# A change to a kernel

A Trainium2 kernel in raw Bass for eight cores. Each change is traced through the code before it is run; then its result is given, and at the end why.

## The inputs

From the reference program:

~~~python
kernel_name = 'mk_recurrent_d1_jaxref_1024_42da5b'
def setup_inputs(seed: int = 0):
    np.random.seed(seed)
    _w = jnp.asarray
    def _L0_attn_setup():
        import jax, jax.numpy as jnp
        import numpy as np
        DIM_IN, DIM_OUT, DIM_INNER = (1024, 1024, 512)
        key = jax.random.key(seed)
        k1, k2, k3, k4 = jax.random.split(key, 4)
        x = jax.random.normal(k1, (4, 2048, DIM_IN), dtype=jnp.float32)
        w_qkv = jax.random.uniform(k2, (DIM_INNER * 3, DIM_IN), dtype=jnp.float32, minval=-1.0, maxval=1.0) / np.sqrt(DIM_IN)
        w_out = jax.random.uniform(k3, (DIM_OUT, DIM_INNER), dtype=jnp.float32, minval=-1.0, maxval=1.0) / np.sqrt(DIM_INNER)
        b_out = jax.random.uniform(k4, (DIM_OUT,), dtype=jnp.float32, minval=-1.0, maxval=1.0) / np.sqrt(DIM_INNER)
        return {'x': x, 'w_qkv': w_qkv, 'w_out': w_out, 'b_out': b_out}
    _L0_attn_in = _L0_attn_setup()
    def _L0_ffn_setup():
        import jax, jax.numpy as jnp
        import numpy as np
        DIM = 1024
        HIDDEN = 3072
        SCALE = 1.0 / 127.0
        def _dequant(w_int, dtype):
            return w_int.astype(dtype) * jnp.asarray(SCALE, dtype)
        key = jax.random.key(seed)
        k_x, k_g, k_u, k_d = jax.random.split(key, 4)
        x = jax.random.normal(k_x, (4, 2048, DIM), dtype=jnp.float32)
        w_gate = jax.random.randint(k_g, (HIDDEN, DIM), -127, 128, dtype=jnp.int32)
        w_up = jax.random.randint(k_u, (HIDDEN, DIM), -127, 128, dtype=jnp.int32)
        w_down = jax.random.randint(k_d, (DIM, HIDDEN), -127, 128, dtype=jnp.int32)
        return {'x': x, 'w_gate': w_gate, 'w_up': w_up, 'w_down': w_down}
    _L0_ffn_in = _L0_ffn_setup()
    _d = {
        "L0_attn_x": _L0_attn_in["x"],
        "L0_attn_w_qkv": _L0_attn_in["w_qkv"],
        "L0_attn_w_out": _L0_attn_in["w_out"],
        "L0_attn_b_out": _L0_attn_in["b_out"],
        "L0_ffn_w_gate": _L0_ffn_in["w_gate"],
        "L0_ffn_w_up": _L0_ffn_in["w_up"],
        "L0_ffn_w_down": _L0_ffn_in["w_down"],
    }
    _x0 = _d["L0_attn_x"]
    _d["L0_attn_x"] = jax.random.normal(jax.random.fold_in(jax.random.key(seed), 1), (8, 2048, 1024), dtype=_x0.dtype)
    del _x0
    return _d
~~~

## The kernel

This version passes the check below. Parts that the changes do not touch are left out, as marked.

~~~python
import math
import contextlib
import numpy as np
import concourse.bass as bass
import concourse.mybir as mybir
import concourse.bass_utils as _bu
from concourse.bass_utils import run_bass_kernel_spmd
F32 = mybir.dt.float32
FP16 = mybir.dt.float16
I32 = mybir.dt.int32
AF = mybir.ActivationFunctionType
ALU = mybir.AluOpType
AX = mybir.AxisListType
T = 2048
D = 1024
DQ = 512
HID = 3072
NT = T // 128
KD = D // 128
KQ = DQ // 128
EPS = 1e-5
C_ATT = 1.0 / math.sqrt(DQ)
C127 = 1.0 / 127.0
C127SQ = 1.0 / (127.0 * 127.0)
NEG = -1.0e30
SA = 64.0
SP = 16.0
SG = 1.0 / 16.0
SD = 64.0
SH = 1.0 / 512.0
ENGINES = ("sy", "gp", "te", "ve", "se")
A11, A12, A22, S1, S2, S3, S4 = range(7)
LEFT = {1: A11, 2: A12, 3: S4, 4: A22, 5: S1, 6: S2, 7: S3}
B11, B12, B21, B22 = range(4)
T1, T2, T3, N4 = range(4)
RIGHT = {1: ("b", B11), 2: ("b", B21), 3: ("b", B22), 4: ("t", N4),
         5: ("t", T1), 6: ("t", T2), 7: ("t", T3)}
NTB = 4
NCELL = 6
CELL_STEPS = [("g", 1), ("g", 6), ("g", 5), ("u", 1), ("u", 6), ("u", 5), ("g", 2),
              ("g", 3), ("g", 7), ("u", 2), ("u", 3), ("u", 7), ("g", 4), ("u", 4)]
DOWN_STEPS = [1, 6, 5, 7, 3, 4, 2]
NSLOT = NCELL * len(CELL_STEPS) + NCELL * len(DOWN_STEPS)
NGRP = NSLOT // 2
RING = 11
class Queues:
    def __init__(self):
        self.ops = {e: [] for e in ENGINES}
        self.cnt = {}
        self.seen = {e: {} for e in ENGINES}
    def sem(self, name):
        self.cnt[name] = 0
    def wait(self, eng, *toks):
        for tok in toks:
            if tok is None:
                continue
            sem, val = tok
            assert 0 < val <= self.cnt[sem], (eng, tok, self.cnt[sem])
            if self.seen[eng].get(sem, 0) < val:
                self.seen[eng][sem] = val
                self.ops[eng].append(("w", sem, val))
    def op(self, eng, fn, inc=True):
        sem = {"te": "pe", "ve": "ve", "se": "se", "gp": "gp"}[eng]
        self.ops[eng].append(("c", fn, sem if inc else None, 1))
        if not inc:
            return None
        self.cnt[sem] += 1
        return (sem, self.cnt[sem])
    def dma(self, eng, out, in_, sem):
        self.ops[eng].append(("c", lambda e: e.dma_start(out=out, in_=in_), sem, 16))
        self.cnt[sem] += 16
        return (sem, self.cnt[sem])
    def tok(self, sem):
        return (sem, self.cnt[sem])
def build_program():
    nc = bass.Bass("TRN2", target_bir_lowering=False)
    x_d = nc.dram_tensor("x", [T, D], F32, kind="ExternalInput")
    wqkvT_d = nc.dram_tensor("wqkvT", [D, 3 * DQ], F32, kind="ExternalInput")
    woutT_d = nc.dram_tensor("woutT", [DQ, D], F32, kind="ExternalInput")
    brow_d = nc.dram_tensor("brow", [1, D], F32, kind="ExternalInput")
    wprep_d = nc.dram_tensor("wprep", [3 * NCELL, 128, 4, 1024], I32, kind="ExternalInput")
    ident_d = nc.dram_tensor("ident", [128, 128], F32, kind="ExternalInput")
    mask_d = nc.dram_tensor("mask", [128, 128], F32, kind="ExternalInput")
    out_d = nc.dram_tensor("out", [T, D], F32, kind="ExternalOutput")
    sscr_d = nc.dram_tensor("sscr", [T, D], F32)
    xs_d = nc.dram_tensor("xs_scr", [8, 128, 2, 7, 4, 128], FP16)
    wst_d = nc.dram_tensor("wst_scr", [128, NSLOT, 1024], FP16)
    off = [16896]
    def place(name, shape, dtype, at=None):
        nbytes = int(np.prod(shape[1:])) * mybir.dt.size(dtype)
        o = off[0] if at is None else at
        o = (o + 31) // 32 * 32
        t = nc.alloc_sbuf_tensor_at(name, list(shape), dtype, offset=o)
        off[0] = max(off[0], o + nbytes)
        assert off[0] <= 229200, (name, off[0])
        return t.ap()
    ident = place("identf", [128, 128], F32)
# ... lines 98 to 102 left out
    st12 = place("st12", [128, 4, 12], F32)
    mv = place("mv", [128, 4, 2], F32)
    stdv = place("stdv", [128, 4], F32)
    inv = place("inv", [128, 4], F32)
    negmi = place("negmi", [128, 4], F32)
# ... lines 108 to 111 left out
    epsb = place("epsb", [128, 1], F32)
    warm = place("warm", [128, 1], F32)
    base = (off[0] + 31) // 32 * 32
    def at(kb):
        return base + int(kb * 1024)
    xnT = (place("xnT_hi", [128, NT, KD, 128], FP16, at=at(0)),
           place("xnT_lo", [128, NT, KD, 128], FP16, at=at(32)))
    qT = (place("qT_hi", [128, KQ, T], FP16, at=at(64)), place("qT_lo", [128, KQ, T], FP16, at=at(80)))
    kT = (place("kT_hi", [128, KQ, T], FP16, at=at(96)), place("kT_lo", [128, KQ, T], FP16, at=at(112)))
    vtk = (place("v_hi", [128, NT, DQ], FP16, at=at(128)), place("v_lo", [128, NT, DQ], FP16, at=at(144)))
    afp = place("a_fp", [128, 4, 512], F32, at=at(96))
    sfp = [place(f"s_fp{i}", [128, 4, 512], F32, at=at(104 + 8 * i)) for i in range(2)]
    ssp = place("s_sp", [128, 2, 4, 512], FP16, at=at(120))
    wvf = place("wvf", [128, KD, DQ], F32, at=at(64))
    wvh = place("wvh", [128, KD, DQ], FP16, at=at(80))
    wvl = place("wvl", [128, KD, DQ], FP16, at=at(88))
    R3 = 160
    xt = [place("xt0", [128, 2, D], F32, at=at(R3)), place("xt1", [128, 2, D], F32, at=at(R3 + 33))]
    xnsc = place("xnsc", [128, 2, D], F32, at=at(R3 + 8))
    pfull = place("pfull", [128, T], F32, at=at(R3))
    pT = (place("pT_hi", [128, NT, 128], FP16, at=at(R3 + 8)),
          place("pT_lo", [128, NT, 128], FP16, at=at(R3 + 12)))
    wqf = place("wqf", [128, 2, KD, 128], F32, at=at(R3 + 16))
    wqh = place("wqh", [128, 2, KD, 128], FP16, at=at(R3 + 24))
    wql = place("wql", [128, 2, KD, 128], FP16, at=at(R3 + 28))
    wo = [[place(f"wo_{n}{hw}", [128, D], FP16, at=at(R3 + o)) for hw, o in enumerate(os)]
# ... lines 138 to 162 left out
    ps = nc.alloc_psum_tensor("ps", [128, 4096], F32).ap()
    psA = ps[:, 0:2048]
    psB = ps[:, 2048:3072]
    psC = ps[:, 3072:4096]
    def bank(b):
        return ps[:, b * 512:(b + 1) * 512]
    k = Queues()
    sems = (["pe", "ve", "se", "gp", "dC", "dC2", "dX0", "dX1", "dX2", "dX3", "dWq0", "dWq1", "dWv0", "dWv1", "dWo", "dS0", "dS1",
             "dP0", "dP1", "dQ0", "dQ1", "dZ0", "dZ1", "dXS", "dE0", "dE1", "dL0", "dL1"]
            + [f"dO{i}" for i in range(8)]
            + [f"rg{i}" for i in range(RING)])
    for s in sems:
        k.sem(s)
    def copy(eng, out, in_, scale=None):
        if eng == "se":
            if scale is None:
                return k.op("se", lambda e: e.activation(out, in_, AF.Copy))
            return k.op("se", lambda e: e.activation(out, in_, AF.Copy, scale=scale))
        return k.op("ve", lambda e: e.tensor_copy(out, in_))
    def tt(out, a, b, op):
        return k.op("ve", lambda e: e.tensor_tensor(out, a, b, op))
    def gp_tt(out, a, b, op):
        return k.op("gp", lambda e: e.tensor_tensor(out, a, b, op))
    def stt(out, a, sc, b, op0, op1):
        return k.op("ve", lambda e: e.scalar_tensor_tensor(out, a, sc, b, op0, op1))
    def mm(out, lhsT, rhs, start, stop, inc=False, shared=False):
        return k.op("te", lambda e: e.matmul(out, lhsT, rhs, start=start, stop=stop,
                                             skip_group_check=shared), inc=inc)
    def mm_group(out, terms):
        n = len(terms)
        tok = None
        for j, (lhsT, rhs) in enumerate(terms):
            tok = mm(out, lhsT, rhs, j == 0, j == n - 1, inc=(j == n - 1))
        return tok
    def three(a, b):
        return [(a[0], b[0]), (a[0], b[1]), (a[1], b[0])]
    x_r = x_d.ap().rearrange("(i p) d -> i p d", p=128)
    wq_r = wqkvT_d.ap().rearrange("(c p) e -> p c e", p=128)
    NP = NT // 2
    x_tok = {}
    ln_used = {}
    wq_tok = [None] * 8
    wsplit = [None] * 8
    wuse = [None] * 8
    def x_load(z):
        for h in range(2):
            if z >= 2:
                k.wait("sy", ln_used[z - 2, h])
            x_tok[z, h] = k.dma("sy", xt[z % 2][:, h], x_r[z + 8 * h], f"dX{2 * (z % 2) + h}")
    def wq_load(mi):
        if mi >= 2:
            k.wait("sy", wsplit[mi - 2])
        wq_tok[mi] = k.dma("sy", wqf[:, mi % 2], wq_r[:, :, mi * 128:(mi + 1) * 128], f"dWq{mi % 2}")
    x_load(0)
    t_const = k.dma("sy", ident, ident_d.ap(), "dC")
    t_wv = [k.dma("sy", wvf[:, 4 * h:4 * h + 4], wq_r[:, 4 * h:4 * h + 4, 1024:1536], f"dWv{h}") for h in range(2)]
    x_load(1)
    k.dma("sy", maskt, mask_d.ap(), "dC2")
    t_rows = k.dma("sy", brow, brow_d.ap(), "dC2")
    wq_load(0)
    wq_load(1)
    t_ones = k.op("ve", lambda e: e.memset(ones1, 1.0))
    t_eps = k.op("ve", lambda e: e.memset(epsb, EPS))
    k.wait("se", t_eps)
    k.op("se", lambda e: e.activation(warm, epsb, AF.Sqrt, bias=epsb))
    def w_split(mi):
        k.wait("ve", wq_tok[mi])
        if mi >= 2:
            k.wait("ve", wuse[mi - 2])
        t = k.op("ve", lambda e: e.tensor_scalar_mul(wqh[:, mi % 2], wqf[:, mi % 2], SA))
        k.wait("ve", t)
        wsplit[mi] = stt(wql[:, mi % 2], wqf[:, mi % 2], SA, wqh[:, mi % 2], ALU.mult, ALU.subtract)
    def wv_split(h):
        c = slice(4 * h, 4 * h + 4)
        if h == 0:
            k.wait("ve", t_wv[h])
            t = k.op("ve", lambda e: e.tensor_scalar_mul(wvh[:, c], wvf[:, c], SA))
        else:
            k.wait("se", t_wv[h])
            t = copy("se", wvh[:, c], wvf[:, c], scale=SA)
        k.wait("ve", t, t_wv[h])
        return stt(wvl[:, c], wvf[:, c], SA, wvh[:, c], ALU.mult, ALU.subtract)
    ln_std = {}
    ln_inv = {}
    def ln_stats(z):
        for h in range(2):
            s = 2 * (z % 2) + h
            src = xt[z % 2][:, h]
            k.wait("ve", x_tok[z, h])
            k.op("ve", lambda e, s=s, src=src: e.bn_stats(st12[:, s, 0:6], src[:, 0:512]))
            t = k.op("ve", lambda e, s=s, src=src: e.bn_stats(st12[:, s, 6:12], src[:, 512:1024]))
            k.wait("ve", t)
            t = k.op("ve", lambda e, s=s: e.bn_aggr(mv[:, s], st12[:, s]))
            k.wait("se", t)
            if z >= 2:
                k.wait("se", ln_inv[z - 2, h])
            ln_std[z, h] = k.op("se", lambda e, s=s: e.activation(stdv[:, s:s + 1], mv[:, s, 1:2], AF.Sqrt, bias=epsb))
    def ln_factors(z):
        for h in range(2):
            s = 2 * (z % 2) + h
            k.wait("ve", ln_std[z, h])
            if z >= 2:
                k.wait("ve", ln_used[z - 2, h])
            t = k.op("ve", lambda e, s=s: e.reciprocal(inv[:, s:s + 1], stdv[:, s:s + 1]))
            k.wait("ve", t)
            ln_inv[z, h] = k.op("ve", lambda e, s=s: e.tensor_scalar(negmi[:, s:s + 1], mv[:, s, 0:1], inv[:, s:s + 1],
                                                                     -1.0, ALU.mult, ALU.mult))
    pe_turn = {}
    def ln_apply(z):
        for h in range(2):
            s = 2 * (z % 2) + h
            k.wait("se", ln_inv[z, h])
            if z:
                k.wait("se", pe_turn[z - 1, h])
            ln_used[z, h] = k.op("se", lambda e, s=s, h=h: e.activation(
                xnsc[:, h], xt[z % 2][:, h], AF.Identity, bias=negmi[:, s:s + 1], scale=inv[:, s:s + 1]))
    ps_free = {0: None, 1: None}
    def turn_pair(z):
        for h in range(2):
            pst = (psC, psB)[h]
            k.wait("te", ln_used[z, h], ps_free[h], t_const)
            for c in range(KD):
                o = pst[:, c * 128:(c + 1) * 128]
                i_ = xnsc[:, h, c * 128:(c + 1) * 128]
                pe_turn[z, h] = k.op("te", lambda e, o=o, i_=i_: e.transpose(o, i_, ident), inc=(c % 4 == 3))
                if c == 3:
                    pe_turn[z, "first"] = pe_turn[z, h]
    xn_ok = {}
    s_tok = {}
    spill = {}
    def evac_act(z):
        for h in range(2):
            for half in range(2):
                cs = slice(4 * half, 4 * half + 4)
                src = (psC, psB)[h][:, half * 512:(half + 1) * 512].rearrange("p (c n) -> p c n", c=4)
                k.wait("se", pe_turn[z, h])
                s_tok[h, half] = copy("se", xnT[0][:, z + 8 * h, cs], src)
    def evac_ve(z):
        for h in range(2):
            for half in range(2):
                cs = slice(4 * half, 4 * half + 4)
                src = (psC, psB)[h][:, half * 512:(half + 1) * 512].rearrange("p (c n) -> p c n", c=4)
                k.wait("ve", s_tok[h, half])
                ps_free[h] = xn_ok[z + 8 * h] = tt(xnT[1][:, z + 8 * h, cs], src, xnT[0][:, z + 8 * h, cs],
                                                   ALU.subtract)
    s4_ok = {}
    shi = {}
    slo = {}
    def sums(z):
        t = []
        for h in range(2):
            k.wait("gp", xn_ok[z + 8 * h], s4_ok.get(z - 1))
            t.append(gp_tt(afp[:, 2 * h:2 * h + 2].rearrange("p a n -> p (a n)"),
                           xnT[0][:, z + 8 * h].rearrange("p c n -> p (c n)"),
                           xnT[1][:, z + 8 * h].rearrange("p c n -> p (c n)"), ALU.add))
        a11, a12, a21, a22 = (afp[:, j] for j in range(4))
        out = sfp[z % 2]
        k.wait("gp", *t, shi.get(z - 2), slo.get(z - 2))
        t1 = gp_tt(out[:, 0], a21, a22, ALU.add)
        gp_tt(out[:, 2], a11, a21, ALU.subtract)
        k.wait("gp", t1)
        t2 = gp_tt(out[:, 1], out[:, 0], a11, ALU.subtract)
        k.wait("gp", t2)
        s4_ok[z] = gp_tt(out[:, 3], a12, out[:, 1], ALU.subtract)
    def sums_split(z):
        k.wait("se", s4_ok[z], spill.get(z - 1))
        shi[z] = copy("se", ssp[:, 0], sfp[z % 2])
        k.wait("gp", shi[z], spill.get(z - 1))
        slo[z] = gp_tt(ssp[:, 1], sfp[z % 2], ssp[:, 0], ALU.subtract)
        for hl in range(2):
            k.wait("sy", xn_ok[z], xn_ok[z + 8], slo[z])
            k.dma("sy", xs_d.ap()[z, :, hl, 0:2], xnT[hl][:, z].rearrange("p (a c) n -> p a c n", a=2), f"dZ{z % 2}")
            k.dma("sy", xs_d.ap()[z, :, hl, 2], xnT[hl][:, z + 8, 4:8], f"dZ{z % 2}")
            spill[z] = k.dma("sy", xs_d.ap()[z, :, hl, 3:7],
                             ssp[:, hl].rearrange("p s (c n) -> p s c n", c=4), f"dZ{z % 2}")
    bank_free = {}
    def v_group(tc, b):
        k.wait("te", xn_ok[tc], *bank_free.get(b, ()))
        terms = []
        for kc in range(KD):
            terms.append((kc, three([xnT[0][:, tc, kc], xnT[1][:, tc, kc]], [wvh[:, kc], wvl[:, kc]])))
        for kc, three_ in terms:
            k.wait("te", wv_ok[kc // 4])
            for q, (a, w) in enumerate(three_):
                fin = kc == KD - 1 and q == 2
                t = mm(bank(b), a, w, kc == 0 and q == 0, fin, inc=fin)
        return t
    def evac_hi(b, t, dst, before=()):
        k.wait("se", t, *before)
        return copy("se", dst[0], bank(b))
    def evac_lo(b, t_hi, dst):
        k.wait("ve", t_hi)
        t = tt(dst[1], bank(b), dst[0], ALU.subtract)
        bank_free[b] = (t,)
        return t
    ln_stats(0)
    ln_factors(0)
    ln_apply(0)
    wv_ok = [wv_split(0)]
    turn_pair(0)
    evac_act(0)
    evac_ve(0)
    wv_ok.append(wv_split(1))
    ln_stats(1)
    sums(0)
    ln_factors(1)
    ln_apply(1)
    x_load(2)
    ln_stats(2)
    ln_factors(2)
    for z in range(1, NP + 1):
        last = z == NP
        if not last and z > 1:
            turn_pair(z)
        vt = []
        for h in range(2):
            b = 2 * (z % 2) + h
            vt.append((b, v_group(z - 1 + 8 * h, b)))
            if z == 1 and h == 0:
                turn_pair(z)
        if not last:
            evac_act(z)
            evac_ve(z)
            sums(z)
        if z + 1 < NP:
            ln_apply(z + 1)
            if z + 2 < NP:
                x_load(z + 2)
        vd = [[vtk[hl][:, z - 1 + 8 * h] for hl in range(2)] for h in range(2)]
        th = evac_hi(*vt[0], vd[0])
        evac_lo(vt[0][0], th, vd[0])
        if 2 < z + 2 < NP:
            ln_stats(z + 2)
        th = evac_hi(*vt[1], vd[1])
        evac_lo(vt[1][0], th, vd[1])
        sums_split(z - 1)
        if 2 < z + 2 < NP:
            ln_factors(z + 2)
        if z == NP - 2:
            w_split(0)
        if z == NP - 1:
            w_split(1)
    NUNIT = 3 * NCELL
    NEARLY = 7
# ... lines 407 to 411 left out
    def prep_load(u):
        if u >= NEARLY:
            k.wait("gp", pe_qkv)
        if u >= 2:
            k.wait("gp", st_tok[u - 2])
        else:
            k.wait("gp", pe_ln)
        ld_tok[u] = k.dma("gp", pb[u % 2 + (2 if u >= NEARLY else 0)], wprep_d.ap()[u], f"dP{u % 2}")
    def prep_slot(u, pr):
        kind, c = u // NCELL, u % NCELL
        if kind == 2:
            return NCELL * len(CELL_STEPS) + NCELL * DOWN_STEPS.index(pr) + c
        return len(CELL_STEPS) * c + CELL_STEPS.index(("gu"[kind], pr))
    def prep_unit(u):
# ... lines 426 to 428 left out
        if early:
            k.wait("ve", st_tok[u - 1] if u else ln_used[NP - 1, 1])
        if u >= NEARLY + 2:
            k.wait("ve", st_tok[u - 2])
# ... lines 433 to 437 left out
        a4 = ve_unit[u] = tt(t_[:, N4], b[:, B21], t_[:, T2], ALU.subtract)
        k.wait("sy", ld_tok[u], a4)
        for pr in range(1, 8):
            where, j = RIGHT[pr]
# ... lines 442 to 458 left out
    def sc_base(i):
        return 1024 if i < 8 and i % 2 else 0
    def scores(i):
        qi = slice(i * 128, (i + 1) * 128)
        ncols = (i + 1) * 128
        for b in range((ncols + 511) // 512):
            nb = min(512, ncols - b * 512)
            kj = slice(b * 512, b * 512 + nb)
            lo = sc_base(i) + b * 512
            k.wait("te", kq_ok[i // 4], *sc_free[lo // 512])
            terms = []
            for kc in range(KQ):
                terms += three([qT[0][:, kc, qi], qT[1][:, kc, qi]], [kT[0][:, kc, kj], kT[1][:, kc, kj]])
            pe_sc[i] = mm_group(ps[:, lo:lo + nb], terms)
    def sc_mask(i):
        lo = sc_base(i) + i * 128
        dg = ps[:, lo:lo + 128]
        k.wait("ve", pe_sc[i])
        ve_mask[i] = tt(dg, dg, maskt, ALU.add)
    def softmax(i):
# ... lines 479 to 484 left out
        t = k.op("ve", lambda e: e.tensor_scalar_mul(negcm, negmax, C_ATT / (SA * SA)))
# ... lines 486 to 490 left out
        if i >= 2:
            k.wait("se", inv_ok[i - 2])
        se_exp[i] = k.op("se", lambda e: e.activation(pfull[:, 0:(i + 1) * 128], row, AF.Exp, bias=negcm,
                                                      scale=C_ATT / (SA * SA), accum_out=rsum[i % 2]))
        for b in range((i + 4) // 4):
            sc_free[sc_base(i) // 512 + b] = (se_exp[i],)
    prep_load(0)
    prep_load(1)
    k.wait("te", t_ones, t_rows, ps_free[1])
    for n in range(2):
        t_b = mm(psB[:, n * 512:(n + 1) * 512], ones1, brow[:, n * 512:(n + 1) * 512], True, True, inc=(n == 1))
    k.wait("se", t_b)
    se_bbc = copy("se", b_bc, psB)
    bank_free[4] = bank_free[5] = (se_bbc,)
    bank_free[6] = bank_free[7] = (ps_free[0],)
    all_ok = (xn_ok[NP - 1], xn_ok[NT - 1])
    k_room = (slo[NP - 1], spill[NP - 2], spill[NP - 1])
    wo_r = woutT_d.ap().rearrange("(c p) o -> p c o", p=128)
    def wo_split(hw):
        k.wait("se", t_wo, wsplit[6], wsplit[7], wuse[6], wuse[7] if hw == 3 else None)
        t = copy("se", wo[0][hw], wof[hw], scale=SD)
        k.wait("ve", t)
        wo_lo[hw] = stt(wo[1][hw], wof[hw], SD, wo[0][hw], ALU.mult, ALU.subtract)
    grp = 0
    for mi in range(8):
        if 1 <= mi < 7:
            w_split(mi + 1)
        for n in range(4):
            b = grp % 8
            k.wait("te", wsplit[mi], *all_ok, *bank_free.get(b, ()))
            terms = []
            for kc in range(KD):
                terms += three([wqh[:, mi % 2, kc], wql[:, mi % 2, kc]],
                               [xnT[0][:, 4 * n:4 * n + 4, kc], xnT[1][:, 4 * n:4 * n + 4, kc]])
            t = mm_group(bank(b), terms)
            cols = slice(n * 512, (n + 1) * 512)
            dst = [x[:, mi % 4, cols] for x in (qT if mi < 4 else kT)]
            room = k_room if mi >= 4 else ()
            t = evac_hi(b, t, dst, room)
            k.wait("ve", *room)
            t = evac_lo(b, t, dst)
            if mi == 7:
                kq_ok[n] = t
                if n == 0:
# ... lines 535 to 552 left out
        if mi == 6:
            k.wait("sy", st_tok[NEARLY - 1], st_tok[NEARLY - 2], ve_unit[NEARLY - 1])
            for hw in range(KQ):
                t_wo = k.dma("sy", wof[hw], wo_r[:, hw], "dWo")
# ... lines 557 to 560 left out
    wo_split(3)
    k.wait("gp", k.tok("dZ0"), k.tok("dZ1"), pe_qkv)
    prep_load(NEARLY)
    prep_load(NEARLY + 1)
    ring_tok = [None] * (NTB * NGRP)
    ring_use = [None] * (NTB * NGRP)
    RING_A = 8
    def ring_load(n):
        if n >= NTB * NGRP:
            return
        gi = n % NGRP
        if n >= RING:
            k.wait("sy", ring_use[n - RING])
        elif n >= RING_A:
            k.wait("sy", k.tok("pe"), *stl_sent)
        if n < RING:
            k.wait("sy", st_tok[NUNIT - 1], st_tok[NUNIT - 2])
        ring_tok[n] = k.dma("sy", ring[n % RING], wst_d.ap()[:, 2 * gi:2 * gi + 2], f"rg{n % RING}")
    def turn(i, g, ready):
        b = 4 + g % 2
        k.wait("te", se_exp[i], *tr_free[b])
        jmax = min(4, i + 1 - g * 4)
        for j4 in range(jmax):
# ... lines 584 to 588 left out
        src = bank(b).rearrange("p (c n) -> p c n", c=4)[:, 0:jmax]
# ... lines 590 to 598 left out
    def values(i, ready):
        nonlocal av_free
        k.wait("te", *av_free)
        for j in range(i + 1):
            if j % 4 == 0:
                k.wait("te", ready[j // 4])
            for m in range(KQ):
                o = bank(6)[:, m * 128:(m + 1) * 128]
# ... lines 607 to 618 left out
    def project(i, n2):
        nonlocal out_free
        cols = slice(n2 * 512, (n2 + 1) * 512)
        oa = oaT[i % 2]
        k.wait("te", oa_ok[i], *out_free)
        terms = []
        for kc in range(KQ):
# ... lines 626 to 630 left out
        if n2 == 1:
            k.wait("sy", t)
            stl_sent[i % 2] = k.dma("sy", sscr_d.ap()[i * 128:(i + 1) * 128], stl[i % 2], f"dS{i % 2}")
    unit_at = {2, 4, 6, 7, 8, 9, 10, 11, 12, 13, 14}
# ... lines 635 to 651 left out
        inv_ok[i] = k.op("ve", lambda e, iv=iv: e.tensor_scalar_mul(iv, iv, 1.0 / (SA * SP * SG * SD)))
# ... lines 653 to 678 left out
    GB = {"g": (0, 1, 2), "u": (3, 4, 5)}
    DB = {1: (6, 7), 2: (6, 7), 6: (1, 4), 7: (1, 4), 4: (1, 4), 5: (2, 5), 3: (2, 5)}
# ... lines 681 to 685 left out
    def product(tb, kind, pr):
        b = GB[kind][{1: 0, 2: 0, 6: 1, 7: 1, 4: 1, 5: 2, 3: 2}[pr]]
        n, s = divmod(slot_no[0], 2)
        slot_no[0] += 1
        k.wait("te", ring_tok[n], xs_tok, free[b])
        c = LEFT[pr]
        for hp in range(2):
# ... lines 693 to 703 left out
    def tail_ops(c, tk):
        t_s1 = [None]
        def s12():
            k.wait("ve", tk["h21"], *d_busy.get("f34", ()))
            t = tt(fh[:, S1], u_s1, fh[:, A22], ALU.add)
            k.wait("ve", t, tk["h11"])
            t_s1[0] = tt(fh[:, S2], fh[:, S1], fh[:, A11], ALU.subtract)
        def s34():
            k.wait("ve", *d_busy.get("f56", ()))
            tk["s3"] = tt(fh[:, S3], fh[:, A11], u_s1, ALU.subtract)
            k.wait("ve", t_s1[0], tk["h12"])
            tk["s4"] = tt(fh[:, S4], fh[:, A12], fh[:, S2], ALU.subtract)
        def dst(hl, lo, hi):
            return hA[hl][:, lo:hi, 2 * c:2 * c + 2].rearrange("p s a n -> p s (a n)")
        def hi_a():
            k.wait("se", pe_down, tk["h22"], tk["h11"], tk["h12"])
            tk["ha"] = copy("se", dst(0, 0, 3), fh[:, 0:3])
        def hi_s():
            k.wait("se", tk["s4"])
            tk["hs"] = copy("se", dst(0, 3, 7), fh[:, 3:7])
        def lo_a():
            k.wait("ve", tk["ha"])
            tk["la"] = h_ready[(c, "a")] = tt(dst(1, 0, 3), fh[:, 0:3], dst(0, 0, 3), ALU.subtract)
        def lo_s():
            k.wait("ve", tk["hs"])
            h_ready[(c, "s")] = tt(dst(1, 3, 7), fh[:, 3:7], dst(0, 3, 7), ALU.subtract)
        return {0: [s12], 1: [s34, hi_a], 2: [lo_a, hi_s], 3: [lo_s]}
    def silu(out, in_, scale):
        return k.op("se", lambda e: e.activation(out, in_, AF.Silu, scale=scale))
    def cell(tb, c, tail, prev):
        tk = {}
        for idx, (kind, pr) in enumerate(CELL_STEPS):
            t = product(tb, kind, pr)
            a, b, g = (bank(x) for x in GB[kind])
            if kind == "g":
                if pr == 1:
                    k.wait("se", t, prev.get("c21g"))
                    tk["s1g"] = copy("se", g_s1, a)
                    free[0] = tk["s1g"]
                elif pr == 6:
                    k.wait("ve", t, tk["s1g"], prev.get("h12"))
                    free[1] = tk["u2g"] = tt(g_u2, b, g_s1, ALU.add)
                elif pr == 5:
                    k.wait("ve", t, tk["s1g"], prev.get("h22"))
                    free[2] = tk["s15g"] = tt(g_s15, g, g_s1, ALU.add)
                elif pr == 2:
                    k.wait("se", t, prev.get("h21"))
                    free[0] = tk["sg11"] = silu(g_c11, a, C127)
                elif pr == 3:
# ... lines 753 to 766 left out
            else:
                if pr == 1:
                    k.wait("se", t, prev.get("s3"))
                    free[3] = tk["s1u"] = copy("se", u_s1, a)
                elif pr == 6:
# ... lines 772 to 776 left out
                elif pr == 2:
                    k.wait("ve", t, tk["sg11"], prev.get("ha"), prev.get("la"))
                    free[3] = tk["h11"] = stt(fh[:, A11], a, SH, g_c11, ALU.mult, ALU.mult)
                elif pr == 3:
# ... lines 781 to 809 left out
    def sx_load(n):
        if n >= len(all_blk):
            return
        ti, hb = all_blk[n]
        if n >= 2:
            k.wait("gp", sx_use[n - 2])
        k.wait("gp", *s_all)
        k.dma("gp", sx[n % 2][:, 0], s_q[ti, hb], f"dL{n % 2}")
        sx_tok[n] = k.dma("gp", sx[n % 2][:, 1], x_q[ti, hb], f"dL{n % 2}")
# ... lines 819 to 821 left out
    def finish_block(buf, t_g):
# ... lines 823 to 829 left out
        eng = "sy" if n >= len(all_blk) - 2 else "gp"
        k.wait(eng, t)
        o_tok[n] = k.dma(eng, o_q[ti, hb], buf, f"dE{n % 2}" if eng == "sy" else f"dO{n % 8}")
        sx_load(n + 2)
        return o_tok[n]
    SC = C127SQ / SH
    def down(tb, tail):
        nonlocal pe_down
        tk = {}
        for idx, pr in enumerate(DOWN_STEPS):
# ... lines 840 to 846 left out
            for js in ((0,), (1,)) if split else ((0, 1),):
                for u in range(NCELL):
                    n, s = divmod(first_slot + u, 2)
                    k.wait("te", ring_tok[n], *(free[banks[j]] for j in js), h_ready[(u, "a" if c < 3 else "s")])
                    for hp in range(2):
                        w = ring[n % RING][:, s, hp * 512:(hp + 1) * 512]
# ... lines 853 to 866 left out
            for j in range(2):
                b = bank(banks[j])
                t = ts[j]
                if pr == 1:
                    k.wait("se", t, d_busy.get(("s1", j)))
                    free[banks[j]] = tk["s1", j] = copy("se", d_s1[j], b)
                elif pr == 6:
# ... lines 874 to 878 left out
                elif pr == 2:
                    k.wait("se", t, d_busy.get(("g", j)))
                    free[banks[j]] = x = silu(d_g[j], b, SC)
                    done.append((d_g[j], x))
# ... lines 883 to 899 left out
    for tb in range(NTB):
# ... lines 901 to 906 left out
        if tb + 1 < NTB:
            k.wait("gp", pe_cells)
            for pr in range(2):
                t_xs = k.dma("gp", xs[:, pr], xs_d.ap()[2 * (tb + 1) + pr], "dXS")
# ... lines 911 to 913 left out
    for s in sems:
        if s.startswith("d") or s.startswith("rg"):
            k.wait("sy", k.tok(s))
    with contextlib.ExitStack() as stack:
        sem_objs = {s: stack.enter_context(nc.semaphore(s)) for s in k.cnt}
        block = stack.enter_context(nc.Block())
        def body(eng_name):
            def run(eng):
                for item in k.ops[eng_name]:
                    if item[0] == "w":
                        eng.wait_ge(sem_objs[item[1]], item[2])
                    else:
                        _, fn, inc, amt = item
                        ins = fn(eng)
                        if inc is not None:
                            ins.then_inc(sem_objs[inc], amt)
            return run
        block.sync(body("sy"))
        block.gpsimd(body("gp"))
        block.tensor(body("te"))
# ... lines 934 to 936 left out
_PROG_CACHE = {}
def _lay_gu(w):
    a = w.T.reshape(2, 4, 128, 2, NCELL, 2, 128)
    a = a.transpose(4, 2, 0, 3, 5, 1, 6)
    return a.reshape(NCELL, 128, 4, 1024)
def _lay_d(w):
    a = w.T.reshape(2, NCELL, 2, 128, 2, 512)
    a = a.transpose(1, 3, 0, 4, 2, 5)
    return a.reshape(NCELL, 128, 4, 1024)
# ... lines 946 to 955 left out
    ident = np.eye(128, dtype=np.float32)
# ... lines 957 to 971 left out
~~~

## The check

Each version is built for the chip and then run in the instruction-level simulator with its race detector on. The run must end, and the outputs must be finite and agree with the reference within bounds. A version can fail by a data race, a semaphore race, a deadlock, NaN or inf, wrong values, a read of memory that it has not written, or a refusal by the build. The simulator fills memory that was never written with NaN and refuses most reads of bytes that still belong to an earlier tile.

## Change 1, to the kernel above

~~~diff
--- before.py
+++ after.py
@@ -119,12 +119,13 @@
     qT = (place("qT_hi", [128, KQ, T], FP16, at=at(64)), place("qT_lo", [128, KQ, T], FP16, at=at(80)))
     kT = (place("kT_hi", [128, KQ, T], FP16, at=at(96)), place("kT_lo", [128, KQ, T], FP16, at=at(112)))
     vtk = (place("v_hi", [128, NT, DQ], FP16, at=at(128)), place("v_lo", [128, NT, DQ], FP16, at=at(144)))
-    afp = place("a_fp", [128, 4, 512], F32, at=at(96))
+    a_ev = place("a_ev", [128, D], F32, at=at(96))
+    a_od = [place(f"a_od{i}", [128, D], F32, at=at(72 + 4 * i)) for i in range(2)]
     sfp = [place(f"s_fp{i}", [128, 4, 512], F32, at=at(104 + 8 * i)) for i in range(2)]
-    ssp = place("s_sp", [128, 2, 4, 512], FP16, at=at(120))
-    wvf = place("wvf", [128, KD, DQ], F32, at=at(64))
+    ssp = [place(f"s_sp{i}", [128, 2, 4, 512], FP16, at=at(o)) for i, o in enumerate((88, 120))]
+    wvf = place("wvf", [128, KD, DQ], F32, at=at(128))
     wvh = place("wvh", [128, KD, DQ], FP16, at=at(80))
-    wvl = place("wvl", [128, KD, DQ], FP16, at=at(88))
+    wvl = place("wvl", [128, KD, DQ], FP16, at=at(64))
     R3 = 160
     xt = [place("xt0", [128, 2, D], F32, at=at(R3)), place("xt1", [128, 2, D], F32, at=at(R3 + 33))]
     xnsc = place("xnsc", [128, 2, D], F32, at=at(R3 + 8))
@@ -167,7 +168,7 @@
     def bank(b):
         return ps[:, b * 512:(b + 1) * 512]
     k = Queues()
-    sems = (["pe", "ve", "se", "gp", "dC", "dC2", "dX0", "dX1", "dX2", "dX3", "dWq0", "dWq1", "dWv0", "dWv1", "dWo", "dS0", "dS1",
+    sems = (["pe", "ve", "se", "gp", "dC", "dC2", "dX0", "dX1", "dX2", "dX3", "dWq0", "dWq1", "dWv0", "dWv1", "dWv2", "dWv3", "dWo", "dS0", "dS1",
              "dP0", "dP1", "dQ0", "dQ1", "dZ0", "dZ1", "dXS", "dE0", "dE1", "dL0", "dL1"]
             + [f"dO{i}" for i in range(8)]
             + [f"rg{i}" for i in range(RING)])
@@ -204,23 +205,24 @@
     wq_tok = [None] * 8
     wsplit = [None] * 8
     wuse = [None] * 8
-    def x_load(z):
-        for h in range(2):
-            if z >= 2:
-                k.wait("sy", ln_used[z - 2, h])
-            x_tok[z, h] = k.dma("sy", xt[z % 2][:, h], x_r[z + 8 * h], f"dX{2 * (z % 2) + h}")
+    def x_load(z, h):
+        eng = "sy"
+        if z >= 2:
+            eng = "se"
+            k.wait("se", ln_used[z - 2, h])
+        x_tok[z, h] = k.dma(eng, xt[z % 2][:, h], x_r[z + 8 * h], f"dX{2 * (z % 2) + h}")
     def wq_load(mi):
         if mi >= 2:
             k.wait("sy", wsplit[mi - 2])
         wq_tok[mi] = k.dma("sy", wqf[:, mi % 2], wq_r[:, :, mi * 128:(mi + 1) * 128], f"dWq{mi % 2}")
-    x_load(0)
+    x_load(0, 0)
+    x_load(0, 1)
     t_const = k.dma("sy", ident, ident_d.ap(), "dC")
-    t_wv = [k.dma("sy", wvf[:, 4 * h:4 * h + 4], wq_r[:, 4 * h:4 * h + 4, 1024:1536], f"dWv{h}") for h in range(2)]
-    x_load(1)
+    t_wv = [k.dma("sy", wvf[:, 2 * q:2 * q + 2], wq_r[:, 2 * q:2 * q + 2, 1024:1536], f"dWv{q}") for q in range(4)]
+    x_load(1, 0)
+    x_load(1, 1)
     k.dma("sy", maskt, mask_d.ap(), "dC2")
     t_rows = k.dma("sy", brow, brow_d.ap(), "dC2")
-    wq_load(0)
-    wq_load(1)
     t_ones = k.op("ve", lambda e: e.memset(ones1, 1.0))
     t_eps = k.op("ve", lambda e: e.memset(epsb, EPS))
     k.wait("se", t_eps)
@@ -232,120 +234,119 @@
         t = k.op("ve", lambda e: e.tensor_scalar_mul(wqh[:, mi % 2], wqf[:, mi % 2], SA))
         k.wait("ve", t)
         wsplit[mi] = stt(wql[:, mi % 2], wqf[:, mi % 2], SA, wqh[:, mi % 2], ALU.mult, ALU.subtract)
-    def wv_split(h):
-        c = slice(4 * h, 4 * h + 4)
-        if h == 0:
-            k.wait("ve", t_wv[h])
-            t = k.op("ve", lambda e: e.tensor_scalar_mul(wvh[:, c], wvf[:, c], SA))
+    wv_hi = [None] * 4
+    wv_ok = [None] * 4
+    def wv_round(eng, q):
+        c = slice(2 * q, 2 * q + 2)
+        k.wait(eng, t_wv[q])
+        if eng == "ve":
+            wv_hi[q] = k.op("ve", lambda e: e.tensor_scalar_mul(wvh[:, c], wvf[:, c], SA))
         else:
-            k.wait("se", t_wv[h])
-            t = copy("se", wvh[:, c], wvf[:, c], scale=SA)
-        k.wait("ve", t, t_wv[h])
-        return stt(wvl[:, c], wvf[:, c], SA, wvh[:, c], ALU.mult, ALU.subtract)
+            wv_hi[q] = copy("se", wvh[:, c], wvf[:, c], scale=SA)
+    def wv_rest(q):
+        c = slice(2 * q, 2 * q + 2)
+        k.wait("ve", wv_hi[q], t_wv[q])
+        wv_ok[q] = stt(wvl[:, c], wvf[:, c], SA, wvh[:, c], ALU.mult, ALU.subtract)
     ln_std = {}
     ln_inv = {}
-    def ln_stats(z):
-        for h in range(2):
-            s = 2 * (z % 2) + h
-            src = xt[z % 2][:, h]
-            k.wait("ve", x_tok[z, h])
-            k.op("ve", lambda e, s=s, src=src: e.bn_stats(st12[:, s, 0:6], src[:, 0:512]))
-            t = k.op("ve", lambda e, s=s, src=src: e.bn_stats(st12[:, s, 6:12], src[:, 512:1024]))
-            k.wait("ve", t)
-            t = k.op("ve", lambda e, s=s: e.bn_aggr(mv[:, s], st12[:, s]))
-            k.wait("se", t)
-            if z >= 2:
-                k.wait("se", ln_inv[z - 2, h])
-            ln_std[z, h] = k.op("se", lambda e, s=s: e.activation(stdv[:, s:s + 1], mv[:, s, 1:2], AF.Sqrt, bias=epsb))
-    def ln_factors(z):
-        for h in range(2):
-            s = 2 * (z % 2) + h
-            k.wait("ve", ln_std[z, h])
-            if z >= 2:
-                k.wait("ve", ln_used[z - 2, h])
-            t = k.op("ve", lambda e, s=s: e.reciprocal(inv[:, s:s + 1], stdv[:, s:s + 1]))
-            k.wait("ve", t)
-            ln_inv[z, h] = k.op("ve", lambda e, s=s: e.tensor_scalar(negmi[:, s:s + 1], mv[:, s, 0:1], inv[:, s:s + 1],
-                                                                     -1.0, ALU.mult, ALU.mult))
+    def ln_stats(z, h):
+        s = 2 * (z % 2) + h
+        src = xt[z % 2][:, h]
+        k.wait("ve", x_tok[z, h])
+        k.op("ve", lambda e: e.bn_stats(st12[:, s, 0:6], src[:, 0:512]))
+        t = k.op("ve", lambda e: e.bn_stats(st12[:, s, 6:12], src[:, 512:1024]))
+        k.wait("ve", t)
+        t = k.op("ve", lambda e: e.bn_aggr(mv[:, s], st12[:, s]))
+        k.wait("se", t)
+        if z >= 2:
+            k.wait("se", ln_inv[z - 2, h])
+        ln_std[z, h] = k.op("se", lambda e: e.activation(stdv[:, s:s + 1], mv[:, s, 1:2], AF.Sqrt, bias=epsb))
+    def ln_factors(z, h):
+        s = 2 * (z % 2) + h
+        k.wait("ve", ln_std[z, h])
+        if z >= 2:
+            k.wait("ve", ln_used[z - 2, h])
+        t = k.op("ve", lambda e: e.reciprocal(inv[:, s:s + 1], stdv[:, s:s + 1]))
+        k.wait("ve", t)
+        ln_inv[z, h] = k.op("ve", lambda e: e.tensor_scalar(negmi[:, s:s + 1], mv[:, s, 0:1], inv[:, s:s + 1],
+                                                            -1.0, ALU.mult, ALU.mult))
     pe_turn = {}
-    def ln_apply(z):
-        for h in range(2):
-            s = 2 * (z % 2) + h
-            k.wait("se", ln_inv[z, h])
-            if z:
-                k.wait("se", pe_turn[z - 1, h])
-            ln_used[z, h] = k.op("se", lambda e, s=s, h=h: e.activation(
-                xnsc[:, h], xt[z % 2][:, h], AF.Identity, bias=negmi[:, s:s + 1], scale=inv[:, s:s + 1]))
-    ps_free = {0: None, 1: None}
-    def turn_pair(z):
-        for h in range(2):
-            pst = (psC, psB)[h]
-            k.wait("te", ln_used[z, h], ps_free[h], t_const)
-            for c in range(KD):
-                o = pst[:, c * 128:(c + 1) * 128]
-                i_ = xnsc[:, h, c * 128:(c + 1) * 128]
-                pe_turn[z, h] = k.op("te", lambda e, o=o, i_=i_: e.transpose(o, i_, ident), inc=(c % 4 == 3))
-                if c == 3:
-                    pe_turn[z, "first"] = pe_turn[z, h]
+    def ln_apply(z, h):
+        s = 2 * (z % 2) + h
+        k.wait("se", ln_inv[z, h])
+        if z:
+            k.wait("se", pe_turn[z - 1, h])
+        ln_used[z, h] = k.op("se", lambda e: e.activation(
+            xnsc[:, h], xt[z % 2][:, h], AF.Identity, bias=negmi[:, s:s + 1], scale=inv[:, s:s + 1]))
+    ps_free = {0: (), 1: ()}
+    def turn_rows(z, h):
+        pst = (psC, psB)[h]
+        k.wait("te", ln_used[z, h], *ps_free[h], t_const)
+        for c in range(KD):
+            o = pst[:, c * 128:(c + 1) * 128]
+            i_ = xnsc[:, h, c * 128:(c + 1) * 128]
+            pe_turn[z, h] = k.op("te", lambda e, o=o, i_=i_: e.transpose(o, i_, ident), inc=(c % 4 == 3))
+            if c == 3:
+                pe_turn[z, h, "first"] = pe_turn[z, h]
     xn_ok = {}
     s_tok = {}
     spill = {}
-    def evac_act(z):
-        for h in range(2):
-            for half in range(2):
-                cs = slice(4 * half, 4 * half + 4)
-                src = (psC, psB)[h][:, half * 512:(half + 1) * 512].rearrange("p (c n) -> p c n", c=4)
-                k.wait("se", pe_turn[z, h])
-                s_tok[h, half] = copy("se", xnT[0][:, z + 8 * h, cs], src)
-    def evac_ve(z):
-        for h in range(2):
-            for half in range(2):
-                cs = slice(4 * half, 4 * half + 4)
-                src = (psC, psB)[h][:, half * 512:(half + 1) * 512].rearrange("p (c n) -> p c n", c=4)
-                k.wait("ve", s_tok[h, half])
-                ps_free[h] = xn_ok[z + 8 * h] = tt(xnT[1][:, z + 8 * h, cs], src, xnT[0][:, z + 8 * h, cs],
-                                                   ALU.subtract)
     s4_ok = {}
+    od_ok = {}
+    def evac_act(z, h):
+        for half in range(2):
+            cs = slice(4 * half, 4 * half + 4)
+            src = (psC, psB)[h][:, half * 512:(half + 1) * 512].rearrange("p (c n) -> p c n", c=4)
+            k.wait("se", pe_turn[z, h] if half else pe_turn[z, h, "first"])
+            s_tok[h, half] = copy("se", xnT[0][:, z + 8 * h, cs], src)
+    def evac_ve(z, h):
+        for half in range(2):
+            cs = slice(4 * half, 4 * half + 4)
+            src = (psC, psB)[h][:, half * 512:(half + 1) * 512].rearrange("p (c n) -> p c n", c=4)
+            k.wait("ve", s_tok[h, half])
+            xn_ok[z + 8 * h] = tt(xnT[1][:, z + 8 * h, cs], src, xnT[0][:, z + 8 * h, cs], ALU.subtract)
+        ps_free[h] = (xn_ok[z + 8 * h],)
+    def keep_odd(z):
+        k.wait("se", xn_ok[z + 8], s4_ok.get(z - 2))
+        od_ok[z] = copy("se", a_od[z % 2], psB)
+        ps_free[1] += (od_ok[z],)
     shi = {}
     slo = {}
     def sums(z):
-        t = []
-        for h in range(2):
-            k.wait("gp", xn_ok[z + 8 * h], s4_ok.get(z - 1))
-            t.append(gp_tt(afp[:, 2 * h:2 * h + 2].rearrange("p a n -> p (a n)"),
-                           xnT[0][:, z + 8 * h].rearrange("p c n -> p (c n)"),
-                           xnT[1][:, z + 8 * h].rearrange("p c n -> p (c n)"), ALU.add))
-        a11, a12, a21, a22 = (afp[:, j] for j in range(4))
+        k.wait("gp", xn_ok[z], s4_ok.get(z - 1))
+        t = gp_tt(a_ev, xnT[0][:, z].rearrange("p c n -> p (c n)"), xnT[1][:, z].rearrange("p c n -> p (c n)"), ALU.add)
+        a11, a12 = a_ev[:, 0:512], a_ev[:, 512:1024]
+        a21, a22 = a_od[z % 2][:, 0:512], a_od[z % 2][:, 512:1024]
         out = sfp[z % 2]
-        k.wait("gp", *t, shi.get(z - 2), slo.get(z - 2))
+        k.wait("gp", od_ok[z], shi.get(z - 2), slo.get(z - 2))
         t1 = gp_tt(out[:, 0], a21, a22, ALU.add)
+        k.wait("gp", t)
         gp_tt(out[:, 2], a11, a21, ALU.subtract)
         k.wait("gp", t1)
         t2 = gp_tt(out[:, 1], out[:, 0], a11, ALU.subtract)
         k.wait("gp", t2)
         s4_ok[z] = gp_tt(out[:, 3], a12, out[:, 1], ALU.subtract)
     def sums_split(z):
-        k.wait("se", s4_ok[z], spill.get(z - 1))
-        shi[z] = copy("se", ssp[:, 0], sfp[z % 2])
-        k.wait("gp", shi[z], spill.get(z - 1))
-        slo[z] = gp_tt(ssp[:, 1], sfp[z % 2], ssp[:, 0], ALU.subtract)
+        dst = ssp[z % 2]
+        k.wait("se", s4_ok[z], spill.get(z - 2))
+        shi[z] = copy("se", dst[:, 0], sfp[z % 2])
+        k.wait("gp", shi[z], spill.get(z - 2))
+        slo[z] = gp_tt(dst[:, 1], sfp[z % 2], dst[:, 0], ALU.subtract)
         for hl in range(2):
             k.wait("sy", xn_ok[z], xn_ok[z + 8], slo[z])
             k.dma("sy", xs_d.ap()[z, :, hl, 0:2], xnT[hl][:, z].rearrange("p (a c) n -> p a c n", a=2), f"dZ{z % 2}")
             k.dma("sy", xs_d.ap()[z, :, hl, 2], xnT[hl][:, z + 8, 4:8], f"dZ{z % 2}")
             spill[z] = k.dma("sy", xs_d.ap()[z, :, hl, 3:7],
-                             ssp[:, hl].rearrange("p s (c n) -> p s c n", c=4), f"dZ{z % 2}")
+                             dst[:, hl].rearrange("p s (c n) -> p s c n", c=4), f"dZ{z % 2}")
     bank_free = {}
-    def v_group(tc, b):
+    def v_part(tc, b, quarters):
         k.wait("te", xn_ok[tc], *bank_free.get(b, ()))
-        terms = []
-        for kc in range(KD):
-            terms.append((kc, three([xnT[0][:, tc, kc], xnT[1][:, tc, kc]], [wvh[:, kc], wvl[:, kc]])))
-        for kc, three_ in terms:
-            k.wait("te", wv_ok[kc // 4])
-            for q, (a, w) in enumerate(three_):
-                fin = kc == KD - 1 and q == 2
-                t = mm(bank(b), a, w, kc == 0 and q == 0, fin, inc=fin)
+        for q in quarters:
+            k.wait("te", wv_ok[q])
+            for kc in (2 * q, 2 * q + 1):
+                for n, (a, w) in enumerate(three([xnT[0][:, tc, kc], xnT[1][:, tc, kc]], [wvh[:, kc], wvl[:, kc]])):
+                    fin = kc == KD - 1 and n == 2
+                    t = mm(bank(b), a, w, kc == 0 and n == 0, fin, inc=fin)
         return t
     def evac_hi(b, t, dst, before=()):
         k.wait("se", t, *before)
@@ -355,49 +356,84 @@
         t = tt(dst[1], bank(b), dst[0], ALU.subtract)
         bank_free[b] = (t,)
         return t
-    ln_stats(0)
-    ln_factors(0)
-    ln_apply(0)
-    wv_ok = [wv_split(0)]
-    turn_pair(0)
-    evac_act(0)
-    evac_ve(0)
-    wv_ok.append(wv_split(1))
-    ln_stats(1)
+    ln_stats(0, 0)
+    ln_factors(0, 0)
+    ln_apply(0, 0)
+    turn_rows(0, 0)
+    ln_stats(0, 1)
+    evac_act(0, 0)
+    wv_round("ve", 0)
+    ln_factors(0, 1)
+    ln_apply(0, 1)
+    x_load(2, 0)
+    x_load(2, 1)
+    turn_rows(0, 1)
+    wv_round("ve", 1)
+    wv_rest(0)
+    evac_ve(0, 0)
+    evac_act(0, 1)
+    wv_round("se", 2)
+    wv_round("se", 3)
+    wv_rest(1)
+    evac_ve(0, 1)
+    wv_rest(2)
+    keep_odd(0)
+    ln_stats(1, 0)
+    wv_rest(3)
+    ln_factors(1, 0)
+    ln_apply(1, 0)
+    x_load(3, 0)
+    ln_stats(1, 1)
+    ln_factors(1, 1)
+    ln_apply(1, 1)
+    x_load(3, 1)
     sums(0)
-    ln_factors(1)
-    ln_apply(1)
-    x_load(2)
-    ln_stats(2)
-    ln_factors(2)
+    for h in range(2):
+        ln_stats(2, h)
+        ln_factors(2, h)
     for z in range(1, NP + 1):
         last = z == NP
-        if not last and z > 1:
-            turn_pair(z)
-        vt = []
-        for h in range(2):
-            b = 2 * (z % 2) + h
-            vt.append((b, v_group(z - 1 + 8 * h, b)))
-            if z == 1 and h == 0:
-                turn_pair(z)
+        vb = [2 * (z % 2) + h for h in range(2)]
+        vt = [None, None]
+        if z == 1:
+            for qs in ((0, 1), (2, 3)):
+                for h in range(2):
+                    vt[h] = v_part(8 * h, vb[h], qs)
+            for h in range(2):
+                turn_rows(z, h)
+        else:
+            if not last:
+                for h in range(2):
+                    turn_rows(z, h)
+            for h in range(2):
+                vt[h] = v_part(z - 1 + 8 * h, vb[h], range(4))
         if not last:
-            evac_act(z)
-            evac_ve(z)
+            for h in range(2):
+                evac_act(z, h)
+                evac_ve(z, h)
+        if z + 1 < NP:
+            for h in range(2):
+                ln_apply(z + 1, h)
+                if z + 3 < NP:
+                    x_load(z + 3, h)
+        if not last:
+            keep_odd(z)
             sums(z)
-        if z + 1 < NP:
-            ln_apply(z + 1)
-            if z + 2 < NP:
-                x_load(z + 2)
+        if z == 1:
+            wq_load(0)
+            wq_load(1)
         vd = [[vtk[hl][:, z - 1 + 8 * h] for hl in range(2)] for h in range(2)]
-        th = evac_hi(*vt[0], vd[0])
-        evac_lo(vt[0][0], th, vd[0])
+        th = evac_hi(vb[0], vt[0], vd[0])
+        evac_lo(vb[0], th, vd[0])
         if 2 < z + 2 < NP:
-            ln_stats(z + 2)
-        th = evac_hi(*vt[1], vd[1])
-        evac_lo(vt[1][0], th, vd[1])
+            for h in range(2):
+                ln_stats(z + 2, h)
+        th = evac_hi(vb[1], vt[1], vd[1])
+        evac_lo(vb[1], th, vd[1])
         sums_split(z - 1)
         if 2 < z + 2 < NP:
-            ln_factors(z + 2)
+            for h in range(2):
+                ln_factors(z + 2, h)
         if z == NP - 2:
             w_split(0)
         if z == NP - 1:
@@ -496,15 +532,15 @@
             sc_free[sc_base(i) // 512 + b] = (se_exp[i],)
     prep_load(0)
     prep_load(1)
-    k.wait("te", t_ones, t_rows, ps_free[1])
+    k.wait("te", t_ones, t_rows, *ps_free[1])
     for n in range(2):
         t_b = mm(psB[:, n * 512:(n + 1) * 512], ones1, brow[:, n * 512:(n + 1) * 512], True, True, inc=(n == 1))
     k.wait("se", t_b)
     se_bbc = copy("se", b_bc, psB)
     bank_free[4] = bank_free[5] = (se_bbc,)
-    bank_free[6] = bank_free[7] = (ps_free[0],)
+    bank_free[6] = bank_free[7] = ps_free[0]
     all_ok = (xn_ok[NP - 1], xn_ok[NT - 1])
-    k_room = (slo[NP - 1], spill[NP - 2], spill[NP - 1])
+    room_ok = (s4_ok[NP - 1], slo[NP - 1], spill[NP - 2], spill[NP - 1])
     wo_r = woutT_d.ap().rearrange("(c p) o -> p c o", p=128)
     def wo_split(hw):
         k.wait("se", t_wo, wsplit[6], wsplit[7], wuse[6], wuse[7] if hw == 3 else None)
@@ -525,7 +561,7 @@
             t = mm_group(bank(b), terms)
             cols = slice(n * 512, (n + 1) * 512)
             dst = [x[:, mi % 4, cols] for x in (qT if mi < 4 else kT)]
-            room = k_room if mi >= 4 else ()
+            room = room_ok if mi >= 2 else ()
             t = evac_hi(b, t, dst, room)
             k.wait("ve", *room)
             t = evac_lo(b, t, dst)
~~~

### Trace

1. The hunks, in order.
 - Layout: `a_ev` at 96 KiB; `a_od` at 72 and 76; `ssp` becomes two buffers at 88 and 120; `wvf` moves to 128 and `wvl` to 64.
 - Semaphores `dWv2` and `dWv3` are added.
 - `x_load(z, h)` goes on queue `se` from z=2. The `wv` loads become four quarters, and `wq_load(0/1)` moves into trip z=1.
 - `wv_split` becomes `wv_round` and `wv_rest`. The layer-norm helpers work per half.
 - `turn_rows` and `evac_act` use a "first" token. `keep_odd` copies `psB` to `a_od`, and `ps_free` holds tuples.
 - `sums` and `sums_split` use the new buffers, with `spill` distance 2. `v_part` takes quarters.
 - The prologue and the loop are reordered.
 - `room_ok` replaces `k_room` and applies from `mi >= 2`.

2. Map in KiB: xnT 0-64, wvl 64-72, a_od 72-76 and 76-80, wvh 80-88, ssp0 88-96, a_ev 96-100, sfp 104-112 and 112-120, ssp1 120-128, wvf 128-144. The sizes are a_od 1024*4 = 4 KiB, ssp 2*4*512*2 = 8 KiB and wvf 8*512*4 = 16 KiB. No two of these overlap while in use together, and `off` does not grow. The overlays needing orders are v_hi on wvf, qT_hi on wvl and a_od, qT_lo on wvh and ssp0, and kT on a_ev, sfp and ssp1.

3. Can v_hi overwrite wvf too early? The first write is `evac_hi` in trip z=1, after `vt[0]`. That token comes from the (2, 3) part, behind `k.wait("te", wv_ok[q])` for all q. Each `wv_ok[q]` is the last reader of its quarter, and `wv_rest` itself waited on `wv_hi[q]`. The overlay is ordered.

4. qT: each mi takes 4 KiB of the hi and lo halves. mi 0 and 1 cover 64-72 and 80-88, which are wvl and wvh. Their last readers are V matmuls, and `evac_hi` waits for a later matmul's token. The Trainium skill's TensorE page says MATMULs start and complete in program order. mi 2 and 3 cover 72-80 and 88-96, the homes of a_od and ssp0. There `room = room_ok if mi >= 2` waits on `s4_ok[7]`, `slo[7]`, `spill[6]` and `spill[7]`, on both `se` and `ve`. The last reads of a_od are in sums(6) and sums(7), and the gp count of `s4_ok[7]` includes both. The last read of ssp0 is spill[6]. kT from mi=4 has the same waits.

5. x loads: x_load(2, 0) on `se` waits `ln_used[0, 0]`, the last reader of xt[0][:, 0]; `bn_stats` came before it through `ln_inv`. x_load(3, h) follows ln_apply(1, h). In the loop, trip 1 loads 4 and trip 4 loads 7, each after `ln_apply(z + 1, h)`. Does `dX0` mix increments? The second DMA starts after `ln_used`, so after the first reached 16 and was awaited. The DMA page permits issue from ACT as HWDGE, and this is a plain fp32 copy.

6. Statistics: slots s=0 and 1 are reused at z=2. `bn_aggr` for z=2 follows the `ln_std[0, h]` wait on `ve`. Sqrt(2) waits `ln_inv[0, h]`, and the reciprocal waits `ln_used[0, h]`. Trip z=1 computes stats(3), whose `x_tok[3, h]` exists. Trip 5 computes stats(7), loaded in trip 4. The lambdas now capture `s` and `src` of separate calls, so no late binding occurs.

7. PSUM: `turn_rows` increments at c=3 and c=7. c 0-3 fill the first bank of the pair and c 4-7 the second. `evac_act` half 0 waits "first", so ScalarE reads bank 6 while TensorE writes bank 7: different banks. `evac_ve` reads each half after `s_tok[h, half]`.

8. Does `keep_odd` collide on banks 4 and 5? It waits `xn_ok[z + 8]`, the last VectorE read there. The next transposes wait `*ps_free[1]`, which is (xn_ok, od_ok) after `ps_free[1] += (od_ok[z],)`. keep_odd(0) is traced before turn_rows(1, 1), and keep_odd(z) before turn_rows(z+1, 1). After the loop, the bias matmul into `psB` waits the same tuple with od_ok[7].

9. Reuse of a_od[z % 2]: `k.wait("se", xn_ok[z + 8], s4_ok.get(z - 2))` covers its readers in sums(z-2). Column order matches: transpose c lands at c*128 and xnT is `p c n`. So a21 is columns 0-511 in both forms. Values are the unrounded fp32 instead of hi+lo, no less accurate. The operation is a ScalarE PSUM read into fp32 SBUF, a legal form.

10. `sums`: a_ev is written after `s4_ok(z-1)`. The subtraction into out[:, 2] comes after the wait on `t`. out[:, 1] waits t1, and the final one waits t2; t2's wait value covers `t` too. sfp reuse waits `shi` and `slo` of z-2. GpSimd touches SBUF only.

11. `sums_split` for z=2 writes ssp[0] after spill[0] on both `se` and `gp`. `dZ0` reaches 96 for z=0. The z=2 DMAs are issued only after slo[2], itself behind the wait for 96, so no later increment can meet that wait. The same holds at z=6 and, on `dZ1`, at z=7.

12. V groups at z=1: banks 2 and 3 alternate (0, 1), (0, 1), (2, 3), (2, 3). Start is true only at kc=0, n=0. The PSUM page puts a zero region within one bank, so bank 3's start leaves bank 2's bits alone. The first parts return None, but the later calls overwrite `vt[h]` with real tokens.

13. Cycles? In the prologue `se` runs sqrt00, apply00, sqrt01, evac00, apply01, loads, evac01, round2, round3, keep_odd(0), sqrt10. `ve` runs stats00, factors00, stats01, round0, factors01, round1, rest0, evac_ve00, rest1, evac_ve01, rest2, stats10, rest3. rest2 needs round2, and keep_odd(0) needs evac_ve01; both lie earlier. In trip z, sums(z) on `gp` needs od_ok[z], and keep_odd(z) needs only s4_ok[z-2]. slo[z-1] follows sums(z), with shi[z-1] needing s4_ok[z-1] from the previous trip. In trip 8, spill[7] needs slo[7], which nothing later on `gp` precedes. No loop forms.

14. `wq_load(0/1)` have no waits and are issued in trip 1; `w_split(0)` comes in trip 6. wqf at R3+16 is clear of xt and xnsc. The lines defining `pe_ln` and `pb` are left out. The pe_turn[7, h] and ln_used[7, 1] keys keep their meaning. Semaphores total 49, against the 256 on the core, of which some are reserved.

15. Every new overlay and reuse traced has an ordering wait. The riskiest is qT at mi 2 and 3 over a_od and ssp0, closed by `room = room_ok if mi >= 2`. Next is `keep_odd`'s read of psB, closed by its wait on `xn_ok[z + 8]` and, for the next transposes, by `ps_free[1] += (od_ok[z],)`. The forecast is a pass, with the residual doubt in left-out lines.

Verdict before the run: it passes the check (chance of passing: 88 in 100).

### Result

The version passed the check. It also gave the right result on a Trainium2 chip.

## Why change 1 passed

A near version failed with a data race:

~~~text
PsumBankConflict: PSUM bank conflict (core 0): Activation READ(ps) and the earlier DVE READ(ps) both use PSUM bank 4, partitions 0-31, and nothing orders them: the earlier instruction is DVE instruction #19 and engine Activation is only synchronized with DVE instructions through #13.
Prior Instruction I-12588 : DVE TensorTensor out=[dt.float16@xnT_lo_62_set+8192:[[16384, 128], [1, 512]]] in=[dt.float32@ps_set+2048:[[4096, 128], [1, 512]], dt.float16@xnT_hi_61_set+8192:[[16384, 128], [1, 512]]] op=AluOpType.subtract  update:S[ve]++1
[cut]
~~~

From that version to this one:

~~~diff
--- before.py
+++ after.py
@@ -308,5 +308,5 @@
         ps_free[h] = (xn_ok[z + 8 * h],)
     def keep_odd(z):
-        k.wait("se", pe_turn[z, 1], s4_ok.get(z - 2))
+        k.wait("se", xn_ok[z + 8], s4_ok.get(z - 2))
         od_ok[z] = copy("se", a_od[z % 2], psB)
         ps_free[1] += (od_ok[z],)
@@ -412,6 +412,4 @@
                 evac_act(z, h)
                 evac_ve(z, h)
-            keep_odd(z)
-            sums(z)
         if z + 1 < NP:
             for h in range(2):
@@ -419,4 +417,7 @@
                 if z + 3 < NP:
                     x_load(z + 3, h)
+        if not last:
+            keep_odd(z)
+            sums(z)
         if z == 1:
             wq_load(0)
~~~

The easiest place to break is the new third reader of `psB`. `keep_odd` has ScalarE copy banks 4 and 5 to `a_od`, while `evac_ve(z, 1)` has VectorE read the same banks for the lo half. Both only read, so no data dependence suggests a wait. The rule comes from the message, and the Trainium skill's PSUM page agrees: two engines on one bank and quadrant collide, reads against reads included.

The line that holds is `k.wait("se", xn_ok[z + 8], s4_ok.get(z - 2))`, since `xn_ok[z + 8]` is the token of VectorE's second and last read.

The near version waited `pe_turn[z, 1]`, which orders the copy only behind the transposes. Its message names DVE instruction #19, a subtract reading `ps_set+2048` into `xnT_lo` at +8192. Counted from 1 over the printed prologue, that is half 0 of `evac_ve(0, 1)`, in bank 4. #13 is the `negmi` op behind `ln_inv[0, 1]`, the last VectorE token ScalarE had waited for. The Activation reader is likely `keep_odd(0)`.

The next writer is held too: `ps_free[1] += (od_ok[z],)` makes later transposes wait for the copy. Moving `keep_odd` after `ln_apply` in the loop changes queue order, not this protection.

The trace in hindsight. The forecast was right. Step 8 decided it: it asked whether `keep_odd` collides on banks 4 and 5 and closed it with the wait on `xn_ok[z + 8]`, the very token the near version lacked. The last step ranked the qT overlay as riskier and this read second, a ranking rather than an error. Recounts agree: 96 on `dZ0` per even z (6 DMAs of 16), 49 semaphores, `qT` at 4 KiB per mi in each half, trip 4 loading 7. One phrase is too strong: step 13 says that `keep_odd(z)` needs only `s4_ok[z-2]`, which holds for its GpSimd tokens alone, since it also waits `xn_ok[z + 8]`, as step 8 says. The verdict does not change. Step 14 rested partly on left-out lines, `pe_ln` and `pb`. The pass settles that doubt for the simulator, and the chip run gave the right result as well.

To carry over. When a change adds a read of a PSUM bank by another engine, check that it waits for the last read by the first engine, not only for the matmul or transpose that filled the bank, and that the next writer waits for both readers.
